# A change to a kernel

A Trainium2 kernel in raw Bass. Each change is traced through the code before it is run; then its result is given, and at the end why.

## The reference

~~~python
import numpy as np
import jax
import jax.numpy as jnp
def _softmax(x, axis=-1):
    return jax.nn.softmax(x, axis=axis)
def _gelu(x):
    return jax.nn.gelu(x, approximate=True)
def _silu(x):
    return jax.nn.silu(x)
def _sigmoid(x):
    return jax.nn.sigmoid(x)
def _layernorm(x, axis=-1, eps=1e-05):
    m = jnp.mean(x, axis=axis, keepdims=True)
    v = jnp.var(x, axis=axis, keepdims=True)
    return (x - m) / jnp.sqrt(v + eps)
def _scatter_add(tgt, idx, src, axis=0):
    return tgt.at[idx].add(src)
def _segment_sum(src, seg, n):
    return jax.ops.segment_sum(src, seg, n)
kernel_name = 'mk_gnn_resnorm_d2_gnn_r16_fe69d6'
def setup_inputs(seed: int=0):
    np.random.seed(seed)
    _w = jnp.asarray
    def _rec_inputs():
        import jax
        import jax.numpy as jnp
        _gk = jax.random.key(seed)
        x = -0.0004402 + 1 * jax.random.normal(jax.random.fold_in(_gk, 1), (6250, 16), jnp.float32)
        src = jax.random.randint(jax.random.fold_in(_gk, 2), (200000,), 0, 6250, jnp.int32)
        dst = jax.random.randint(jax.random.fold_in(_gk, 3), (200000,), 0, 6250, jnp.int32)
        _o = jnp.argsort(dst, stable=True)
        src = src[_o]
        dst = dst[_o]
        edge_attr_16 = -3.57403e-05 + 0.999761 * jax.random.normal(jax.random.fold_in(_gk, 12), (200000, 16), jnp.float32)
        return (x, src, dst, edge_attr_16)
    x, src, dst, edge_attr_16 = _rec_inputs()
    def _L0_gnn_setup():
        import jax, jax.numpy as jnp
        import numpy as np
        N_NODES = 1875
        N_EDGES = 18750
        IN_FEATS = 16
        OUT_FEATS = 16
        EDGE_DIM = 16
        key = jax.random.key(seed)
        ks = jax.random.split(key, 8)
        feat = jax.random.normal(ks[0], (N_NODES, IN_FEATS), dtype=jnp.float32)
        efeat = jax.random.normal(ks[1], (N_EDGES, EDGE_DIM), dtype=jnp.float32)
        W_msg = jax.random.normal(ks[2], (EDGE_DIM, IN_FEATS * OUT_FEATS), dtype=jnp.float32) * 0.1
        b_msg = jnp.zeros((IN_FEATS * OUT_FEATS,), dtype=jnp.float32)
        W_attn = jax.random.normal(ks[3], (EDGE_DIM, IN_FEATS * OUT_FEATS), dtype=jnp.float32) * 0.1
        b_attn = jnp.zeros((IN_FEATS * OUT_FEATS,), dtype=jnp.float32)
        src = jax.random.randint(ks[4], (N_EDGES,), 0, N_NODES, dtype=jnp.int32)
        dst = jax.random.randint(ks[5], (N_EDGES,), 0, N_NODES, dtype=jnp.int32)
        return {'feat': feat, 'efeat': efeat, 'W_msg': W_msg, 'b_msg': b_msg, 'W_attn': W_attn, 'b_attn': b_attn, 'src': src, 'dst': dst}
    _L0_gnn_all = _L0_gnn_setup()
    _L0_gnn_in = {k: v for k, v in _L0_gnn_all.items() if k in ('W_msg', 'b_msg', 'W_attn', 'b_attn')}
    del _L0_gnn_all
    def _L1_gnn_setup():
        import jax, jax.numpy as jnp
        import numpy as np
        N_NODES = 6250
        N_EDGES = 200000
        D_FEAT = 16
        key = jax.random.key(seed)
        k1, k2, k3 = jax.random.split(key, 3)
        x = jax.random.normal(k1, (N_NODES, D_FEAT), dtype=jnp.float32)
        edge_index = jax.random.randint(k2, (2, N_EDGES), 0, N_NODES, dtype=jnp.int64)
        edge_attr = jax.random.normal(k3, (N_EDGES, D_FEAT), dtype=jnp.float32)
        return {'x': x, 'edge_index': edge_index, 'edge_attr': edge_attr}
    _L1_gnn_all = _L1_gnn_setup()
    _L1_gnn_in = {k: v for k, v in _L1_gnn_all.items() if k in ()}
    del _L1_gnn_all
    return {'x': x, 'src': src, 'dst': dst, 'edge_attr_16': edge_attr_16, 'L0_gnn_W_msg': _L0_gnn_in['W_msg'], 'L0_gnn_b_msg': _L0_gnn_in['b_msg'], 'L0_gnn_W_attn': _L0_gnn_in['W_attn'], 'L0_gnn_b_attn': _L0_gnn_in['b_attn']}
def reference(x, src, dst, edge_attr_16, L0_gnn_W_msg, L0_gnn_b_msg, L0_gnn_W_attn, L0_gnn_b_attn):
    import jax
    import jax.numpy as jnp
    def _L0_gnn_ref(feat, efeat, W_msg, b_msg, W_attn, b_attn, src, dst):
        import jax, jax.numpy as jnp
        import numpy as np
        N_NODES = 1875
        N_EDGES = 18750
        IN_FEATS = 16
        OUT_FEATS = 16
        EDGE_DIM = 16
        N, in_f = feat.shape
        E = efeat.shape[0]
        w_m = (efeat @ W_msg + b_msg).reshape(E, in_f, -1)
        w_a = (efeat @ W_attn + b_attn).reshape(E, in_f, -1)
        h_src = feat[src][:, :, None]
        e1 = w_m * h_src
        e2 = w_a * h_src
        seg_max = jax.ops.segment_max(e2, dst, num_segments=N)
        ex = jnp.exp(e2 - seg_max[dst])
        denom = jax.ops.segment_sum(ex, dst, num_segments=N)
        attn = ex / denom[dst]
        ft = jax.ops.segment_sum(e1 * attn, dst, num_segments=N)
        return ft.sum(axis=1)
    def _L1_gnn_ref(x, edge_index, edge_attr):
        import jax, jax.numpy as jnp
        import numpy as np
        N_NODES = 6250
        N_EDGES = 200000
        D_FEAT = 16
        nb_node = x.shape[0]
        dst = edge_index[1]
        sums = jax.ops.segment_sum(edge_attr, dst, num_segments=nb_node)
        counts = jax.ops.segment_sum(jnp.ones((edge_attr.shape[0],), dtype=edge_attr.dtype), dst, num_segments=nb_node)
        denom = jnp.where(counts > 0, counts, jnp.ones_like(counts))
        return sums / denom[:, None]
    edge_index = jnp.stack([src, dst])
    x = _layernorm(x + _L0_gnn_ref(x, edge_attr_16, L0_gnn_W_msg, L0_gnn_b_msg, L0_gnn_W_attn, L0_gnn_b_attn, src, dst), axis=-1)
    x = _layernorm(x + _L1_gnn_ref(x, edge_index, edge_attr_16), axis=-1)
    return x
_drawn_inputs = setup_inputs
def setup_inputs(seed=0):
    import zlib
    import numpy as np
    out = dict(_drawn_inputs(seed))
    spreads = {'L0_gnn_b_msg': (0.0, 0.1), 'L0_gnn_b_attn': (0.0, 0.1)}
    factors = {}
    for name, (base, spread) in spreads.items():
        noise = np.random.default_rng([zlib.crc32(name.encode()), seed]).standard_normal(out[name].shape)
        drawn = base * np.exp(spread * noise) if base else spread * noise
        out[name] = jnp.asarray(drawn.astype(out[name].dtype))
    for name, factor in factors.items():
        out[name] = (out[name] * factor).astype(out[name].dtype)
    return out
~~~

## The kernel

This version passes the check below. Parts that the changes do not touch are left out, as marked.

~~~python
import concourse.bass as bass
from concourse import mybir
from contextlib import ExitStack
import math
N = 6250
E = 200000
L = 8
NC = 49
NP = 128 * NC
EB = 512
NB = 391
EC = 1563
# ... lines 13 to 17 left out
ARENA = 47878
RC = 240
NR = 128 * RC
RW = 64
# ... lines 22 to 24 left out
K = 100
# ... lines 26 to 41 left out
CAPS = [56, 45, 43, 41, 40, 40, 39, 38, 38, 37, 37, 36, 36, 36, 35, 35, 35, 34, 34, 34, 33, 33, 33, 32, 32, 32, 32, 31,
        31, 31, 30, 30, 30, 29, 29, 29, 28, 28, 28, 27, 27, 27, 26, 26, 25, 24, 24, 23, 21]
DEG = [c + c % 2 for c in CAPS]
BINS = 64
def sizes(d):
    return min((s for s in ([8] * e + [6] * f for e in range(9) for f in range(4)) if sum(s) == d), key=len)
GRP, FIRST, LAST = [], [], []
# ... lines 49 to 53 left out
NGR = len(GRP)
PAIR, FROM = [], []
# ... lines 56 to 83 left out
HMS = [g + 1 if GRP[g][0] == 0 else LAST[0] + 1 + GRP[g][0] for g in range(NGR)]
FINS = {USED[LAST[k]]: k for k in range(NC)}
NST = len(STEPS) + 4
def gnn_kernel(nc, xt, dst, src, ea, es, wc, cst, out):
    f32, bf16, i32 = mybir.dt.float32, mybir.dt.bfloat16, mybir.dt.int32
    ALU, ACT, AX = mybir.AluOpType, mybir.ActivationFunctionType, mybir.AxisListType
    RECD = nc.dram_tensor("rec_d", [EP, RW], i32, kind="Internal").ap()
    RTD = nc.dram_tensor("rt_d", [NR, 4], f32, kind="Internal").ap()
    NIDD = nc.dram_tensor("nid_d", [NR + 2], f32, kind="Internal").ap()
    E0D = nc.dram_tensor("e0_d", [NR], f32, kind="Internal").ap()
    CND = nc.dram_tensor("cn_d", [NR], f32, kind="Internal").ap()
    MKD = nc.dram_tensor("mk_d", [RC, MW], f32, kind="Internal").ap()
# ... lines 96 to 102 stand in the diff
        def sb(name, shape, dt=f32):
            return ctx.enter_context(nc.sbuf_tensor(name, shape, dt))
        def sem(name):
            return ctx.enter_context(nc.semaphore(name))
        AR = sb("AR", [128, ARENA])
        def arena(lowest=0):
            used = [lowest]
            def take(shape, dt=f32):
                size = math.prod(shape[1:])
                words = size // 2 if dt == bf16 else size
                lo = used[0]
                used[0] += words + words % 2
                assert used[0] <= ARENA, used[0]
                x = AR[0:shape[0], lo:lo + words]
                x = x if dt == f32 else x.bitcast(dt)
                dims = "abcd"[:len(shape) - 1]
                if len(shape) > 2:
                    x = x.rearrange(f"p ({' '.join(dims)}) -> p {' '.join(dims)}", **dict(zip(dims, shape[1:])))
                return x
            return take
        gen, reg = arena(), arena()
        prep = arena(ARENA - 32200)
        OH = prep([128, BINS, NC])
        CUM = prep([128, BINS, NC])
        KI = prep([128, NC], i32)
        KF = prep([128, NC])
        QFR = prep([128, NC])
# ... lines 130 to 136 stand in the diff
        FB = prep([128, NB])
        JK = prep([128, 512])
        WF = prep([17, 512])
        WD = prep([17, 512])
        FLW = prep([1, 512], bf16)
        WH = prep([17, 3, 512], bf16)
        WSQ = prep([17, 512])
        XL = prep([125, 800])
# ... lines 145 to 150 left out
        CS = sb("CS", [128, 884])
        IDN, TRI, E127 = CS[:, 0:128], CS[:, 128:256], CS[:, 256:257]
        NVAL, RID, IO8 = CS[:, 257:307], CS[:, 307:547], CS[:, 547:555]
        SENT, ONE = CS[0:1, 555:557], CS[0:1, 557:685]
        IOTA, CAPB = CS[:, 692:820], CS[:, 820:884]
        IDB = sb("IDB", [128, 128], bf16)
# ... lines 157 to 211 left out
        REC = gen([128, 4, L * RW])
        HM = gen([128, 2, L * 16])
        LT = sb("LT", [K, 3, L * 128], bf16)
# ... lines 215 to 238 left out
        FT, SA = (VALF[:, 16 * NC * k:16 * NC * k + 16 * NC].rearrange("p (c k) -> p c k", k=16) for k in range(2))
        XN = gen([128, NC, 16])
        Y = gen([128, NC, 16])
        Y2 = gen([128, NC, 16])
        ST = gen([128, 4, NC])
        RCN2 = gen([128, NC])
# ... lines 245 to 252 stand in the diff
        CM = reg([128, 2, NC])
        RRT = reg([128, 256])
        TPT = reg([128, 256])
# ... lines 256 to 277 stand in the diff
        PMB = PX[:, 0, :]
        PDN = PX[:, 1:3, :].rearrange("p b e -> p (b e)")
        PDR = PX[:, 2, :]
# ... lines 281 to 291 stand in the diff
        d_ro = [sem(f"d_ro{i}") for i in range(2)]
        d_bl = [sem(f"d_bl{i}") for i in range(8)]
        d_rec = [sem(f"d_rec{i}") for i in range(4)]
        d_mk = [sem(f"d_mk{i}") for i in range(3)]
        d_lt = [sem(f"d_lt{i}") for i in range(3)]
# ... lines 297 to 305 left out
        def fork(eng, regular, general):
            over = eng.alloc_register(f"over_{eng.engine.value}")
            eng.wait_ge(S["v_tot"], 1)
# ... lines 309 to 313 left out
        def hg_sem(g):
            return d_h[GRP[g][0] % 3][GRP[g][3]]
        def hg_count(g):
            k, j0, n, a = GRP[g]
            return 16 * sum(max(0, min(m, CAPS[x] - j)) for x, j, m, y in GRP[:g + 1] if x % 3 == k % 3 and y == a)
        def em(g, lo=0, hi=None):
            hi = GRP[g][2] if hi is None else hi
            return EMR[:, 512 * (AT[g] + lo):512 * (AT[g] + hi)]
        def feat(g, lo=0, hi=None):
# ... lines 323 to 330 stand in the diff
            sp.dma_start(CS[:, :], cst).then_inc(S["d_cs"], 16)
            sp.dma_start(FI[:, :], dst.rearrange("(b e) -> e b", e=EB)[0:1, :],
                         allow_slow_non_contiguous=True).then_inc(S["d_f"], 16)
            sp.dma_start(WF[:, :], wc).then_inc(S["d_w"], 16)
            sp.dma_start(XL[:, :], xt[0:N, :].rearrange("(p c) w -> p (c w)", p=125)).then_inc(S["d_x"], 16)
# ... lines 336 to 342 left out
            sp.wait_ge(S["v_w"], 2)
            sp.wait_ge(S["g_m"], 2)
            for k, part in enumerate((0, 0, 0, 1, 1, 2)):
                sp.dma_start(WS[16 * k:16 * k + 16, :], WH[0:16, part, :]).then_inc(S["d_w2"], 16)
            for k in range(3):
                sp.dma_start(WS[96 + k:97 + k, :], WH[16:17, k, :]).then_inc(S["d_w2"], 16)
            sp.dma_start(WS[99:100, :], FLW[:, :]).then_inc(S["d_w2"], 16)
            for q in range(2, NQE):
# ... lines 351 to 371 stand in the diff
                    sp.dma_start(out[p0 * NC:p1 * NC, :].rearrange("(p c) k -> p c k", c=NC), YB[p0:p1, :, :])\
                      .then_inc(S["d_out"], 16)
                sp.dma_start(out[127 * NC:N, :].unsqueeze(0), YB[127:128, 0:N - 127 * NC, :]).then_inc(S["d_out"], 16)
                sp.wait_ge(S["d_out"], 48)
            def general():
# ... lines 377 to 386 left out
                def record(q):
                    o, n = chunks[q]
                    sp.wait_ge(S["v_x3"], q + 1)
# ... lines 390 to 395 left out
                sp.wait_ge(S["g_b"], 8)
# ... lines 397 to 407 left out
                def mask(t):
# ... lines 409 to 411 left out
                    sp.dma_start(MK[:, t % 3, :], MKD[t:t + 1, :].broadcast_to([128, MW])).then_inc(d_mk[t % 3], 16)
                def copies(t):
                    if t >= 3:
                        sp.wait_ge(S["p_W"], 4 * (t - 3) + 4)
                    sp.dma_start(LT[99:100, t % 3, :], FLGD[t:t + 1, :]).then_inc(d_lt[t % 3], 16)
                    sp.wait_ge(S["a_T"], t + 1)
                    sp.dma_start(LT[48:80, t % 3, :], LT[0:32, t % 3, :]).then_inc(d_lt[t % 3], 16)
                    sp.dma_start(LT[80:96, t % 3, :], LT[0:16, t % 3, :]).then_inc(d_lt[t % 3], 16)
# ... lines 420 to 423 left out
                def masks(t, nt, pace):
# ... lines 425 to 431 left out
                    if t == 4:
                        sp.wait_ge(S["v_tr"], 12)
# ... lines 434 to 437 left out
                    if t == 6:
                        sp.wait_ge(S["d_fl"], 64)
                        for h in range(2):
                            for k in range(2):
                                sp.dma_start(FLG2[:, k, h, :], FLD[k:k + 1, :].broadcast_to([128, RC])).then_inc(S["d_fg"], 16)
                    if t == 8:
                        sp.dma_start(tiles[:, NS:RC, :], DI[:, :].unsqueeze(1).broadcast_to([128, RC - NS, DW])).then_inc(S["d_ini"], 16)
# ... lines 445 to 462 left out
                sp.dma_start(out[127 * NC:N, :].unsqueeze(0), Y2[127:128, 0:N - 127 * NC, :]).then_inc(S["d_out"], 16)
# ... lines 464 to 466 left out
        def _(g):
            g.memset(FLW[:, :], 0.0).then_inc(S["g_m"], 1)
            g.wait_ge(S["g_m"], 1)
            flv = FLW[:, :].rearrange("p (i a o) -> p i a o", a=2, o=16)
            g.memset(flv[:, :, 0, :], PADS).then_inc(S["g_m"], 1)
            g.memset(ONES[:, :], 1.0).then_inc(S["g_m"], 1)
            g.memset(LASTP[:, 0:1], 0.0).then_inc(S["g_m"], 1)
            g.wait_ge(S["g_m"], 4)
            g.memset(LT[96:99, :, :], 1.0).then_inc(S["g_m"], 1)
            g.wait_ge(S["g_m"], 5)
            g.memset(HGF[:, :], 0.0).then_inc(S["g_m"], 1)
            g.memset(NRM[:, :], 0.0).then_inc(S["g_m"], 1)
            dv = dst.rearrange("(b e) -> b e", e=EB)
            for c in range(50):
                g.wait_ge(S["v_q"], c // 5 + 1)
                if c >= 8:
                    g.wait_ge(S["v_blk"], c - 7)
                g.indirect_dma_start(BF[:, c % 8, :], None, dv,
                                     bass.IndirectOffsetOnAxis(ap=QI[:, c:c + 1], axis=0)).then_inc(d_bl[c % 8], 16)
            def regular():
                g.wait_ge(S["v_tab"], 1)
# ... lines 488 to 494 stand in the diff
                    g.indirect_dma_start(XE[:, lo:lo + 17 * DEG[k]], None, es,
                                         bass.IndirectOffsetOnAxis(ap=E0I[:, k:k + 1], axis=0)).then_inc(d_xe[k % 2], 16)
                def feats(k):
                    lo = 17 * roff[k % 2]
                    g.wait_ge(d_xe[k % 2], 16 * (k // 2 + 1))
                    if k >= 3:
                        g.wait_ge(S["v_mult"], FROM[LAST[k - 3] + 1])
                    for h in range(FIRST[k], LAST[k] + 1):
                        if h == FIRST[k] + 1 and k + 1 < NC:
                            runs_of(k + 1)
                        j0, n = GRP[h][1:3]
                        for j in range(j0, min(j0 + n, CAPS[k])):
                            g.indirect_dma_start(feat(h, j - j0, j - j0 + 1), None, xt,
                                                 bass.IndirectOffsetOnAxis(ap=XE[:, lo + 17 * j:lo + 17 * j + 1], axis=0))\
                             .then_inc(hg_sem(h), 16)
                def results(k):
                    g.wait_ge(S["a_out"], k + 1)
                    g.wait_ge(S["v_sa"], k + 1)
# ... lines 513 to 518 stand in the diff
                        results(k - 5)
                for k in range(NC - 5, NC):
                    results(k)
            def general():
                g.memset(M1[:, :], -1.0).then_inc(S["g_b"], 1)
                g.memset(DI[:, :], 0.0).then_inc(S["g_b"], 1)
                g.wait_ge(S["g_b"], 2)
                g.memset(DI[:, 0:256], 1.0).then_inc(S["g_b"], 1)
                g.memset(ZR[:, :], 0.0).then_inc(S["g_b"], 1)
                g.memset(CX[:, 0:1], -1.0).then_inc(S["g_b"], 1)
                g.memset(MC[:, :, :], 0.0).then_inc(S["g_b"], 1)
                g.memset(RSH[:, :, 0:1], 0.0).then_inc(S["g_b"], 1)
                g.memset(CSH[:, :, :, 0:1], 0.0).then_inc(S["g_b"], 1)
# ... lines 532 to 540 left out
                g.wait_ge(S["v_pc"], 1)
# ... lines 542 to 547 left out
                g.wait_ge(S["v_rr"], 3)
# ... lines 549 to 551 left out
                g.dma_start(NIDD[0:1].unsqueeze(0), SENT[:, 0:1]).then_inc(S["d_s1"], 16)
                g.dma_start(NIDD[NR + 1:NR + 2].unsqueeze(0), SENT[:, 1:2]).then_inc(S["d_s1"], 16)
# ... lines 554 to 560 left out
                g.wait_ge(S["v_tr"], 9)
                g.dma_start(MKD.rearrange("(h t) r -> t h r", h=2), MKT[:, :, :]).then_inc(S["d_mkd"], 16)
                g.wait_ge(S["v_rb"], 1)
                g.dma_start(FLGD.rearrange("(h t) (j r) -> t h j r", h=2, j=L), FLGT).then_inc(S["d_mkd"], 16)
                g.wait_ge(S["d_mkd"], 32)
                g.wait_ge(S["v_tr"], 18)
                def rows(t, cover):
# ... lines 568 to 570 left out
                    if t >= 4:
                        g.wait_ge(S["p_T"], t - 3)
                        g.wait_ge(S["v_hm"], t - 3)
                        g.wait_ge(S["v_ev"], t - 3)
# ... lines 575 to 584 left out
                g.wait_ge(S["v_gi"], 1)
# ... lines 586 to 596 left out
        def _(a):
            a.wait_ge(S["d_w"], 16)
            a.activation(WH[:, 0, :], WF[:, :], ACT.Copy).then_inc(S["a_w"], 1)
            a.wait_ge(S["v_w"], 1)
            a.activation(WH[:, 1, :], WD[:, :], ACT.Copy).then_inc(S["a_w"], 1)
            a.activation(WSQ[:, :], WF[:, :], ACT.Square).then_inc(S["a_sq"], 1)
            a.wait_ge(S["d_x"], 16)
            a.activation(XL[:, :], XL[:, :], ACT.Square).then_inc(S["a_sq"], 1)
            for q in range(NQE):
                n = min(QE, EC - QE * q)
                a.wait_ge(d_ea[q % 2], 16 * (q // 2 + 1))
                if q >= 2:
                    a.wait_ge(S["p_sq"], q - 1)
                a.activation(SQ[:, q % 2, 0:n, :], EAL[:, q % 2, 0:16 * n].rearrange("p (e w) -> p e w", w=16), ACT.Square)\
                 .then_inc(S["a_sq"], 1)
            def regular():
                def evac(g):
                    n = GRP[g][2]
# ... lines 615 to 621 stand in the diff
                        a.wait_ge(S["v_fin"], k)
                    a.activation(DNR, PDR, ACT.Copy).then_inc(S["a_dn"], 1)
                def invert(k):
                    a.wait_ge(S["a_dn"], k + 1)
                    a.activation(TPT, DNR[:, 0:256], ACT.Ln).then_inc(S["a_r"], 1)
                    a.wait_ge(S["a_r"], 2 * k + 1)
                    a.activation(RRT[:, :], TPT, ACT.Exp, scale=-1.0).then_inc(S["a_r"], 1)
                def result(k):
                    a.wait_ge(S["v_fin"], k + 1)
                    a.activation(OUTR[:, k, 0:16], FT2[:, k % 2, :], ACT.Copy, scale=POS[:, k:k + 1]).then_inc(S["a_out"], 1)
                def weights(g):
                    k, j0, n, x = GRP[g]
# ... lines 634 to 644 stand in the diff
                        x, w, shift = weights(c)
                        a.wait_ge(S["v_M"], GRP[c][0] + 1)
                        if c >= 1:
                            a.wait_ge(S["v_gm"], 2 * c)
                        a.activation(half(w), x[:, 0:w, :], ACT.Exp, bias=shift).then_inc(S["a_x"], 1)
                        a.wait_ge(S["a_x"], 2 * c + 1)
                        a.activation(x, x, ACT.Exp, bias=shift).then_inc(S["a_exp"], 1)
                    if c is not None:
                        a.wait_ge(S["a_exp"], c + 1)
                        a.wait_ge(S["v_gm"], 2 * c + 1)
                        a.activation(half(w), x[:, w:2 * w, :], ACT.Copy).then_inc(S["a_x"], 1)
                    if p is not None and p + 2 < NGR:
# ... lines 657 to 664 left out
            def general():
                def evac(t):
                    a.wait_ge(S["p_T"], t + 1)
                    if t >= 3:
                        a.wait_ge(S["p_W"], 4 * (t - 3) + 4)
                    a.activation(LT[0:48, t % 3, :], PTB[0:48, :], ACT.Copy).then_inc(S["a_T"], 1)
                def same(t):
# ... lines 672 to 675 left out
                    a.activation(U[:, t % 4, :], UA[:, :], ACT.Relu, bias=1.0, scale=-1.0).then_inc(S["a_u"], 1)
                    a.wait_ge(S["a_u"], 2 * t + 2)
                a.wait_ge(S["g_b"], 8)
                def product(t, j):
                    a.wait_ge(S["v_hm"], t + 1)
                    a.wait_ge(S["p_W"], 4 * t + 2)
                    for i in range(16):
                        x = a.activation(EM[:, t % 3, 512 * j + 32 * i:512 * j + 32 * i + 32],
                                         PW[:, j, 32 * i:32 * i + 32], ACT.Copy,
                                         scale=HM[:, t % 2, 16 * j + i:16 * j + i + 1])
                    x.then_inc(S["a_m"], 1)
                def sums(u):
                    a.wait_ge(S["p_sum"], u + 1)
                    if u >= 4:
                        a.wait_ge(d_st[u % 4], 16 * (u // 4))
                    a.activation(DNS[:, u % 4, :], PDN[:, 0:DW], ACT.Copy).then_inc(S["a_dn"], 1)
# ... lines 692 to 718 left out
                a.wait_ge(S["p_fx"], 1)
                a.activation(FXS[:, :, :], PW[0:120, :, :].rearrange("p (h b) w -> p h (b w)", h=2)[:, :, 0:DW], ACT.Copy)\
                 .then_inc(S["a_fx"], 1)
                for g in range(NG):
# ... lines 723 to 731 left out
                    a.activation(RR, LN, ACT.Exp, scale=-1.0).then_inc(S["a_r"], 1)
# ... lines 733 to 737 left out
        def _(pe):
            pe.wait_ge(S["d_cs"], 16)
            pe.wait_ge(S["v_p"], 1)
            pe.matmul(PMB[:, 0:NB], ONE, FF[:, :], start=True, stop=True).then_inc(S["p_f"], 1)
            pe.wait_ge(S["g_m"], 7)
            pe.wait_ge(S["a_sq"], 1)
            pe.matmul(PDR, ONES[0:17, :], WSQ[:, :], start=True, stop=True).then_inc(S["p_c"], 1)
            pe.wait_ge(S["v_id"], 1)
            for q in range(NQE):
                n = min(QE, EC - QE * q)
                pe.wait_ge(S["a_sq"], q + 3)
                for w in range(16):
                    i = pe.matmul(PW[:, q, 0:n], IDB[:, :], SQ[:, q % 2, 0:n, w], start=(w == 0), stop=(w == 15))
                i.then_inc(S["p_sq"], 1)
            pe.wait_ge(S["v_hist"], 1)
            pe.matmul(PMB[:, 0:BINS], TRI, CNTB[:, :], start=True, stop=True)
            pe.matmul(PMB[:, BINS:2 * BINS], ONES[:, :], CNTB[:, :], start=True, stop=True).then_inc(S["p_hist"], 1)
            pe.wait_ge(S["v_nrm"], 1)
            for x in range(2):
                i = pe.matmul(PDN[0:1, 128 * x:128 * x + 128], NRM[:, 4 + x:5 + x], IDN, start=True, stop=True)
            i.then_inc(S["p_v"], 1)
            def regular():
                for x, (c0, c1) in enumerate(CUTS):
                    pe.wait_ge(S["v_perm"], x + 1)
                    for c in range(c0, c1):
# ... lines 763 to 785 stand in the diff
                        lo = 128 * (PAIR[s][1] + j)
                        i = pe.matmul(PAIRS[s % 2][:, j, :], LT[:, g % 3, lo:lo + 128], WS[:, :], start=True, stop=True)
                    i.then_inc(S["p_W"], 1)
                def gsum(g, lo, hi):
                    k, j0, n, a = GRP[g]
                    for j in range(lo, min(hi, n)):
# ... lines 792 to 801 left out
                        if j == n - 1:
                            i.then_inc(S["p_g"], 1)
# ... lines 804 to 820 left out
            def general():
                pe.wait_ge(S["v_p"], 3)
                pe.matmul(PMB[:, 0:1], TRI, INC[:, NC - 1:NC], start=True, stop=True).then_inc(S["p_o"], 1)
                pe.wait_ge(S["v_p"], 4)
                pe.transpose(PMB[0:4, 0:128], F4[:, :, RC - 1], IDN).then_inc(S["p_x"], 1)
                pe.wait_ge(S["v_p"], 5)
                pe.transpose(PMB[:, 0:4], CX[:, 0:128], CS[0:4, 0:4]).then_inc(S["p_y"], 1)
                pe.wait_ge(S["d_tl"], 64)
                for h in range(2):
                    for k, a in enumerate((TN[:, :, 1:129], TE, TC)):
                        b = (PMB, PDN)[h]
                        pe.transpose(b[:, 128 * k:128 * k + 120], a[:, h, :], CS[0:120, 0:120]).then_inc(S["p_t"], 1)
                pe.wait_ge(S["d_w2"], 160)
                pe.wait_ge(S["v_id"], 1)
                def T(t):
                    pe.wait_ge(d_rec[t % 4], 16 * (t // 4 + 1))
                    if t >= 1:
                        pe.wait_ge(S["a_T"], t)
# ... lines 839 to 841 left out
                    i.then_inc(S["p_T"], 1)
                def W(t, k):
                    if k == 0:
                        pe.wait_ge(S["a_T"], t + 1)
                        pe.wait_ge(d_lt[t % 3], 48 * (t // 3 + 1))
# ... lines 847 to 854 left out
                    i.then_inc(S["p_W"], 1)
                def gsum(t, *slots):
                    for j in slots:
                        if j == 0:
# ... lines 859 to 861 left out
                            pe.matmul(PDN[:, 512:DW], U[:, t % 4, :], EV[:, t % 3, :], start=True, stop=True)\
                              .then_inc(S["p_S"], 1)
# ... lines 864 to 867 left out
                        if j == L - 1:
                            i.then_inc(S["p_sum"], 1)
                def products(t, nt, pace):
# ... lines 871 to 877 left out
                    if t < nt:
                        pe.wait_ge(S["v_rmax"], t + 1)
                        pe.transpose(PMB[:, 0:128], MX[:, 0:128], IDN)
                        pe.transpose(PMB[:, 128:256], MX[:, 128:256], IDN).then_inc(S["p_mT"], 1)
# ... lines 882 to 886 left out
                    if t < nt:
                        pe.wait_ge(S["v_scan"], 2 * t + 2)
                        pe.transpose(PMB[:, 256:384], MT[:, t % 2, 0:128], IDN)
                        pe.transpose(PMB[:, 384:512], MT[:, t % 2, 128:256], IDN).then_inc(S["p_MB"], 1)
# ... lines 891 to 896 left out
                pe.wait_ge(S["v_tr"], 18)
# ... lines 898 to 909 left out
                i.then_inc(S["p_lr"], 1)
# ... lines 911 to 916 left out
                i.then_inc(S["p_fx"], 1)
            fork(pe, regular, general)
        @block.vector
        def _(v):
            chain = [0]
            lk = ctx.enter_context(nc.semaphore("v_link"))
            def link(i):
                chain[0] += 1
                i.then_inc(lk, 1)
                v.wait_ge(lk, chain[0])
            v.wait_ge(S["d_cs"], 16)
            v.tensor_copy(IDB[:, :], IDN).then_inc(S["v_id"], 1)
            v.wait_ge(S["d_f"], 16)
            v.tensor_copy(FF[:, :], FI[:, :]).then_inc(S["v_p"], 1)
            v.wait_ge(S["a_w"], 1)
            v.tensor_tensor(WD[:, :], WF[:, :], WH[:, 0, :], ALU.subtract).then_inc(S["v_w"], 1)
            v.wait_ge(S["a_w"], 2)
            v.tensor_tensor(WH[:, 2, :], WD[:, :], WH[:, 1, :], ALU.subtract).then_inc(S["v_w"], 1)
            v.wait_ge(S["p_f"], 1)
            link(v.tensor_copy(FB[:, :], PMB[:, 0:NB]))
            for g5 in range(10):
# ... lines 938 to 942 left out
                v.tensor_copy(QI[:, s], QF[:, s]).then_inc(S["v_q"], 1)
            for c in range(50):
                v.wait_ge(d_bl[c % 8], 16 * (c // 8 + 1))
                v.tensor_scalar(JK[:, :], BF[:, c % 8, :], NVAL[:, c:c + 1], None, ALU.is_lt, ALU.add,
                                accum_out=CB[:, c:c + 1]).then_inc(S["v_blk"], 1)
                v.wait_ge(S["v_blk"], c + 1)
# ... lines 949 to 954 left out
            v.wait_ge(S["g_m"], 7)
            link(v.tensor_copy(LASTP[:, 1:BINS + 1], CUM[:, :, NC - 1]))
            v.tensor_tensor(CNTB[:, :], LASTP[:, 1:BINS + 1], LASTP[:, 0:BINS], ALU.subtract).then_inc(S["v_hist"], 1)
            for q in range(NQE):
                v.wait_ge(S["p_sq"], q + 1)
                i = v.tensor_reduce(NRM[:, q:q + 1], PW[:, q, 0:min(QE, EC - QE * q)], AX.X, ALU.max)
            link(i)
            v.wait_ge(S["a_sq"], 2)
            v.tensor_reduce(NRM[0:125, 5:6], XL[:, :], AX.X, ALU.max)
            link(v.tensor_reduce(NRM[:, 4:5], NRM[:, 0:NQE], AX.X, ALU.max))
            v.wait_ge(S["p_c"], 1)
            v.tensor_reduce(WID[:, 2:3], PX[0:1, 2, :], AX.X, ALU.max).then_inc(S["v_nrm"], 1)
            v.wait_ge(S["p_v"], 1)
# ... lines 968 to 970 left out
            v.wait_ge(S["p_hist"], 1)
# ... lines 972 to 977 left out
            v.scalar_tensor_tensor(TOT[:, :], SUF[0:1, 0:1], 128.0 * NC - 0.5, VIO[0:1, :], ALU.is_lt, ALU.add).then_inc(S["v_tot"], 1)
            common = chain[0]
            def regular():
# ... lines 981 to 995 left out
                for c0, c1 in CUTS:
                    m = c1 - c0
                    v.tensor_tensor(OHQ[:, c0:c1, :], QFR[:, c0:c1].unsqueeze(2).broadcast_to([128, m, 128]),
                                    IOTA.unsqueeze(1).broadcast_to([128, m, 128]), ALU.is_equal)
                    link(v.tensor_tensor(OHK[:, c0:c1, :], KF[:, c0:c1].unsqueeze(2).broadcast_to([128, m, NC]),
                                         IOTA[:, 0:NC].unsqueeze(1).broadcast_to([128, m, NC]), ALU.is_equal))
                    for x, val in enumerate((NVAL[:, 0:NC], SS[:, 0:NC], DG[:, :])):
                        i = v.tensor_tensor(RH[:, c0:c1, x, :], OHK[:, c0:c1, :],
                                            val[:, c0:c1].unsqueeze(2).broadcast_to([128, m, NC]), ALU.mult)
                    i.then_inc(S["v_perm"], 1)
                v.wait_ge(S["p_perm"], 1)
                v.tensor_copy(E0I, PDN[:, NC:2 * NC])
                v.tensor_copy(NODE, PDN[:, 0:NC])
# ... lines 1009 to 1039 stand in the diff
                        v.wait_ge(hg_sem(g), hg_count(g))
                    if lo == FIRST[k]:
                        v.wait_ge(S["v_ev"], k + 1)
                    n = sum(GRP[g][2] for g in range(lo, hi))
                    h = feat(lo, 0, n).rearrange("p (j i) -> p j i", i=16)
                    v.tensor_tensor(h, h, FLR2[:, k % 2, j0:j0 + n].unsqueeze(2).broadcast_to([128, n, 16]), ALU.max)\
                     .then_inc(S["v_hm"], 1)
                def mult(s):
                    g, j = PAIR[s]
                    k = GRP[g][0]
                    if j == 0:
                        v.wait_ge(S["v_hm"], HMS[g])
                        if OLD[g] is not None:
                            v.wait_ge(S["p_g"], OLD[g] + 1)
                    v.wait_ge(S["p_W"], s + 1)
                    w = PAIRS[s % 2].rearrange("p j (i c) -> p (j i) c", c=32)
                    hb = feat(g, j, j + 2).unsqueeze(2).broadcast_to([128, 32, 32])
                    x = s - FROM[FIRST[k]]
                    v.tensor_tensor_reduce(em(g, j, j + 2).rearrange("p (x c) -> p x c", c=32), w, hb, 1.0, LOW, ALU.mult, ALU.max,
                                           accum_out=MXC[:, k % 2, x:x + 1]).then_inc(S["v_mult"], 1)
                def collapse(k):
                    n = FROM[LAST[k] + 1] - FROM[FIRST[k]]
                    v.wait_ge(S["v_mult"], FROM[LAST[k] + 1])
                    link(v.tensor_reduce(CM[:, 0, k:k + 1], MXC[:, k % 2, 0:n], AX.X, ALU.max))
                    v.tensor_scalar(CM[:, 1, k:k + 1], CM[:, 0, k:k + 1], -1.0, None, ALU.mult).then_inc(S["v_M"], 1)
                def gm(g, h):
                    w = 8 * GRP[g][2]
                    v.wait_ge(S["a_x"], 2 * g + 1 + h)
                    y = em(g).rearrange("p (x a o) -> p x a o", a=2, o=16)[:, w * h:w * h + w, 1, :]
# ... lines 1069 to 1075 stand in the diff
                        v.wait_ge(S["a_out"], k - 1)
                    d = DNR
                    link(v.tensor_tensor(TPT, d[:, 0:256], RRT, ALU.mult))
                    link(v.scalar_tensor_tensor(TPT, TPT, 2.0, RRT, ALU.subtract, ALU.mult))
                    link(v.tensor_tensor(TPT, d[:, 256:512], TPT, ALU.mult))
                    v.tensor_reduce(FT2[:, k % 2, :], TPT.rearrange("p (i o) -> p o i", o=16), AX.X, ALU.add).then_inc(S["v_fin"], 1)
                def layernorm(k):
                    link(v.tensor_reduce(STN[:, 0, :], YA, AX.X, ALU.add))
                    link(v.tensor_scalar(STN[:, 3, :], STN[:, 0, :], 1.0 / 16, None, ALU.mult))
                    link(v.tensor_tensor(YC, YA, wide(STN[:, 3, :]), ALU.subtract))
                    link(v.tensor_tensor(YB, YC, YC, ALU.mult))
                    link(v.tensor_reduce(STN[:, 0, :], YB, AX.X, ALU.add))
# ... lines 1088 to 1135 left out
                v.wait_ge(S["d_yl"], 16)
# ... lines 1137 to 1139 left out
                layernorm(1).then_inc(S["v_ln"], 1)
            def general():
                chain[0] = common
                def diff(q):
                    n, x = chunks[q][1], RB[:, q % 2, :, 0:16]
                    v.wait_ge(d_xi[q % 2], 16 * (q // 2 + 1))
                    v.tensor_tensor(RB[:, q % 2, 0:n, 16:32], x[:, 0:n, :], x.bitcast(bf16)[:, 0:n, 1::2], ALU.subtract)\
                     .then_inc(S["v_x1"], 1)
                def low(q):
                    n, x = chunks[q][1], RB[:, q % 2, :, 16:32]
                    v.wait_ge(S["v_x1"], q + 1)
                    v.tensor_tensor(RB[:, q % 2, 0:n, 32:48], x[:, 0:n, :], x.bitcast(bf16)[:, 0:n, 1::2], ALU.subtract)\
                     .then_inc(S["v_x3"], 1)
# ... lines 1153 to 1159 left out
                v.wait_ge(S["g_b"], 8)
                i = v.tensor_tensor_scan(INC[:, :], NRW[:, :], ZR[:, 0:NC], 0.0, ALU.add, ALU.add)
                i.then_inc(S["v_p"], 2)
                v.wait_ge(S["v_p"], 3)
                link(v.tensor_tensor(T1[:, :], INC[:, :], NRW[:, :], ALU.subtract))
                v.wait_ge(S["p_o"], 1)
# ... lines 1166 to 1171 left out
                v.tensor_tensor(SI[:, :], T1[:, :], NV[:, :, 3], ALU.add).then_inc(S["v_pc"], 1)
# ... lines 1173 to 1188 left out
                v.tensor_copy(GI[:, :], G1[:, :]).then_inc(S["v_gi"], 1)
# ... lines 1190 to 1193 left out
                v.tensor_copy(CY[:, :], F4[:, :, RC - 1]).then_inc(S["v_p"], 1)
                v.wait_ge(S["p_x"], 1)
                link(v.tensor_copy(CT[:, :], PMB[0:4, 0:128]))
                v.tensor_tensor_scan(CX[:, 1:129], CT[:, :], CT[:, :], -1.0, ALU.max, ALU.max).then_inc(S["v_p"], 1)
                v.wait_ge(S["p_y"], 1)
# ... lines 1199 to 1204 left out
                v.tensor_scalar(RCN[:, :], R1[:, :], float(L), 0.0, ALU.min, ALU.max).then_inc(S["v_rr"], 1)
                v.wait_ge(S["v_rr"], 1)
                link(v.scalar_tensor_tensor(R1[:, :], R3[:, :], -1.0, R2[:, :], ALU.mult, ALU.mult))
                v.tensor_tensor(RE[:, :], R2[:, :], R1[:, :], ALU.add).then_inc(S["v_rr"], 1)
                v.scalar_tensor_tensor(RN[:, :], R3[:, :], float(N), F5[:, 0, :], ALU.mult, ALU.max).then_inc(S["v_rr"], 1)
                v.wait_ge(S["d_tl"], 64)
                mk = MKT[:, :, :].rearrange("t h (k r) -> t h k r", k=5)
                v.tensor_copy(mk[:, :, 0, :], TN[:, :, 1:129]).then_inc(S["v_tr"], 1)
                v.tensor_tensor(mk[:, :, 1, :], TN[:, :, 1:129], TN[:, :, 0:128], ALU.not_equal).then_inc(S["v_tr"], 1)
                v.tensor_tensor(mk[:, :, 3, :], TN[:, :, 1:129], TN[:, :, 2:130], ALU.not_equal).then_inc(S["v_tr"], 1)
                v.wait_ge(S["v_tr"], 3)
                v.tensor_scalar(mk[:, :, 1, :], mk[:, :, 1, :], BIG, None, ALU.mult).then_inc(S["v_tr"], 1)
                v.tensor_scalar(mk[:, :, 3, :], mk[:, :, 3, :], BIG, None, ALU.mult).then_inc(S["v_tr"], 1)
                v.wait_ge(S["v_tr"], 5)
                v.memset(mk[:, :, 1, 0:1], BIG).then_inc(S["v_tr"], 1)
                v.memset(mk[:, :, 3, 127:128], BIG).then_inc(S["v_tr"], 1)
                v.wait_ge(S["v_tr"], 7)
                v.tensor_copy(mk[:, :, 2, :], mk[:, :, 1, :]).then_inc(S["v_tr"], 1)
                v.tensor_copy(mk[:, :, 4, :], mk[:, :, 3, :]).then_inc(S["v_tr"], 1)
                v.tensor_tensor(FLT[:, :, 0:1], TN[:, :, 1:2], TN[:, :, 0:1], ALU.is_equal).then_inc(S["v_tr"], 1)
                v.tensor_tensor(FLT[:, :, 1:2], TN[:, :, 128:129], TN[:, :, 1:2], ALU.is_equal).then_inc(S["v_tr"], 1)
# ... lines 1226 to 1229 left out
                v.tensor_tensor(FLT[:, :, 1:2], FLT[:, :, 1:2], FLT[:, :, 0:1], ALU.mult).then_inc(S["v_tr"], 1)
# ... lines 1231 to 1234 left out
                        v.tensor_copy(a[:, 120 * h:120 * h + 120], b[:, 128 * k:128 * k + 120]).then_inc(S["v_tr"], 1)
# ... lines 1236 to 1238 left out
                v.tensor_scalar(VAL[:, :, :], INV[:, :, :], -1.0, 1.0, ALU.mult, ALU.add).then_inc(S["v_rb"], 1)
                v.wait_ge(S["v_rb"], 2)
                v.scalar_tensor_tensor(FLO[:, :, :], VAL[:, :, :], LOW, INV[:, :, :], ALU.mult, ALU.add).then_inc(S["v_rb"], 1)
# ... lines 1242 to 1249 left out
                def edges(t):
                    if t >= 3:
                        v.wait_ge(S["p_S"], t - 2)
                    ef = REC[:, t % 4, :].rearrange("p (j w) -> p j w", w=RW)[:, :, 0:16]
# ... lines 1254 to 1432 left out
~~~

## The check

Each version is built for the chip and then run in the instruction-level simulator with its race detector on. The run must end, and the outputs must be finite and agree with the reference within bounds. A version can fail by a data race, a semaphore race, a deadlock, NaN or inf, wrong values, a read of memory that it has not written, or a refusal by the build. The simulator fills memory that was never written with NaN and refuses most reads of bytes that still belong to an earlier tile. The race detector takes semaphore waits and drains, with what follows from them, as order. Queue order serves between TensorE's matmuls and transposes, except in the row-tile case below; on another engine it does not order a compute instruction's write after an earlier compute instruction's read, whatever the distance. It also counts as data races, when nothing orders them, two engines on one PSUM bank and 32-partition quadrant, reads included; two matmuls from different row tiles of one tiling mode into one bank and quadrant; and two Pool instructions in which different Q7 cores both read or both write the same 16 partitions, the cores being counted from each operand's start partition. A wait on an engine's compute instruction covers its earlier compute instructions. Most reads of SBUF or PSUM bytes last written under another tensor's name are refused, padding included.

## Change 1, to the kernel above

~~~diff
--- before.py
+++ after.py
@@ -96,7 +96,6 @@
     FLD = nc.dram_tensor("fl_d", [2, RC], f32, kind="Internal").ap()
     FLGD = nc.dram_tensor("flg_d", [RC, L * 128], bf16, kind="Internal").ap()
     YD = nc.dram_tensor("y_d", [NP, 32], f32, kind="Internal").ap()
-    FLD2 = nc.dram_tensor("fl2_d", [NC, BINS * 128], bf16, kind="Internal").ap()
     DTD = nc.dram_tensor("dt_d", [ZROW + 1, DW], f32, kind="Internal").ap()
     ctx = ExitStack()
     with ctx:
@@ -130,7 +129,6 @@
         OHK = prep([128, NC, NC])
         RH = prep([128, NC, 3, NC])
         OHQ = prep([128, NC, 128])
-        FLTW = prep([NC, BINS * 64])
         ONES = prep([128, 128])
         FI = prep([1, NB], i32)
         FF = prep([1, NB])
@@ -245,8 +243,9 @@
         hoff = [0, 16 * DEG[0], 16 * (DEG[0] + DEG[1])]
         HGF = reg([128, 16 * (DEG[0] + DEG[1] + DEG[2])])
         roff = [0, DEG[0]]
-        RCT = reg([128, DEG[0] + DEG[1], 48])
         XE = reg([128, 17 * (DEG[0] + DEG[1])], i32)
+        RM = reg([128, DEG[0], 16])
+        XP = reg([128, DEG[0] + DEG[1], K], bf16)
         VLD = reg([128, BINS])
         FLR2 = reg([128, 2, BINS])
         MXC = reg([128, 2, 28])
@@ -256,22 +255,20 @@
         DNR = reg([128, 512])
         FT2 = reg([128, 2, 16])
         OUTR = reg([128, NC, 32])
-        XNN = reg([128, NC, 16])
         RCG = reg([128, NC])
         DEGR = reg([128, NC])
         POS = reg([128, NC])
         NODE = reg([128, NC], i32)
         E0I = reg([128, NC], i32)
-        DEGT = reg([NC, 128])
         EMR = reg([128, RING * 512])
         YN = EMR[:, 0:32 * NC].rearrange("p (c w) -> p c w", w=32)
         YA, YB, YC = (EMR[:, 16 * NC * (2 + x):16 * NC * (3 + x)].rearrange("p (c w) -> p c w", w=16) for x in range(3))
         STN = EMR[:, 16 * NC * 5:16 * NC * 5 + 4 * NC].rearrange("p (x c) -> p x c", c=NC)
+        XNN = EMR[:, 16 * NC * 6:16 * NC * 7].rearrange("p (c w) -> p c w", w=16)
         SUF = sb("SUF", [128, BINS])
         CNTB = sb("CNTB", [128, BINS])
         LASTP = sb("LASTP", [128, BINS + 1])
         VIO = sb("VIO", [128, 1])
-        FLT2 = FLTW.bitcast(bf16).rearrange("p (j q) -> p j q", q=128)
         PW = ctx.enter_context(nc.psum_tensor("PW", [128, 4, 512], f32))
         PTB = ctx.enter_context(nc.psum_tensor("PTB", [128, L * 128], bf16))
         PX = ctx.enter_context(nc.psum_tensor("PX", [128, 3, 512], f32))
@@ -281,11 +278,11 @@
         PAIRS = [PW[:, 0:2, :], PW[:, 2:4, :]]
         EXP = PX[:, 0:2, :].rearrange("p b e -> p (b e)")
         names = """d_cs d_f d_w d_w2 d_sr d_i0 d_ini d_sc0 d_rl d_s1 d_tl d_mkd d_out d_xn d_fl d_fg d_lr d_fx
-            v_hm v_ev v_x1 v_x3 v_tot v_id v_hist v_perm v_tab v_degt v_flg v_low v_M v_sa v_ln v_p v_pc v_q v_blk v_rr v_tr v_rb v_w v_gi
+            v_hm v_ev v_x1 v_x3 v_tot v_id v_hist v_perm v_tab v_low v_M v_sa v_ln v_p v_pc v_q v_blk v_rr v_tr v_rb v_w v_gi
             v_mult v_tree v_rmax v_scan v_gm v_sub v_ex v_fx v_e v_var v_fin
-            p_f p_o p_x p_y p_t p_T p_W p_mT p_S p_MB p_sum p_lr p_fx p_hist p_perm p_deg p_g
+            p_f p_o p_x p_y p_t p_T p_W p_mT p_S p_MB p_sum p_lr p_fx p_hist p_perm p_g
             a_w a_T a_exp a_mc a_dn a_z a_u a_r a_m a_ex a_fx
-            g_m g_b d_flg d_sc d_x a_sq p_sq p_c p_v v_nrm a_x a_out d_y d_yl""".split()
+            g_m g_b d_sc d_x a_sq p_sq p_c p_v v_nrm a_x a_p a_out d_y d_yl""".split()
         S = {n: sem(n) for n in names}
         d_xi = [sem(f"d_xi{i}") for i in range(2)]
         d_hg = [sem(f"d_hg{i}") for i in range(2)]
@@ -323,8 +320,15 @@
             k, j0, n, a = GRP[g]
             hi = n if hi is None else hi
             return HGF[:, hoff[k % 3] + 16 * (j0 + lo):hoff[k % 3] + 16 * (j0 + hi)]
-        def rct(k):
-            return RCT[:, roff[k % 2]:roff[k % 2] + DEG[k], :]
+        def edge(k):
+            lo = 17 * roff[k % 2]
+            return XE[:, lo:lo + 17 * DEG[k]].bitcast(f32).rearrange("p (j w) -> p j w", w=17)[:, :, 1:17]
+        def part(k, lo, hi):
+            return XP[:, roff[k % 2]:roff[k % 2] + DEG[k], lo:hi]
+        def upper(x):
+            return x.bitcast(bf16)[:, :, 1::2]
+        def twice(x):
+            return x.unsqueeze(2).broadcast_to([128, x.shape[1], 2, 16])
         block = ctx.enter_context(nc.Block())
         @block.sync
         def _(sp):
@@ -351,21 +355,8 @@
                 sp.wait_ge(S["a_sq"], q + 1)
                 features(q)
             def regular():
-                sp.wait_ge(S["v_flg"], 1)
-                sp.dma_start(FLD2, FLT2.rearrange("p j q -> p (j q)")).then_inc(S["d_flg"], 16)
+                sp.wait_ge(S["d_y"], 16 * NC)
                 sp.dma_start(XNN, xt[0:NP, :].rearrange("(p c) k -> p c k", c=NC)).then_inc(S["d_xn"], 16)
-                sp.wait_ge(S["d_flg"], 16)
-                def copies(g):
-                    k, j0, n, a = GRP[g]
-                    if g >= 3:
-                        sp.wait_ge(S["p_W"], FROM[g - 2])
-                    sp.dma_start(LT[99:100, g % 3, 0:128 * n], FLD2[k:k + 1, 128 * j0:128 * (j0 + n)]).then_inc(d_lt[g % 3], 16)
-                    sp.wait_ge(S["a_T"], g + 1)
-                    sp.dma_start(LT[48:80, g % 3, 0:128 * n], LT[0:32, g % 3, 0:128 * n]).then_inc(d_lt[g % 3], 16)
-                    sp.dma_start(LT[80:96, g % 3, 0:128 * n], LT[0:16, g % 3, 0:128 * n]).then_inc(d_lt[g % 3], 16)
-                for g in range(NGR):
-                    copies(g)
-                sp.wait_ge(S["d_y"], 16 * NC)
                 sp.dma_start(YN[:, :, :], YD.rearrange("(p c) w -> p c w", c=NC)).then_inc(S["d_yl"], 16)
                 sp.wait_ge(S["v_ln"], 1)
                 for p0, p1 in ((0, 112), (112, 127)):
@@ -488,7 +479,9 @@
                 g.wait_ge(S["g_m"], 6)
                 def runs_of(k):
                     if k >= 2:
-                        g.wait_ge(S["v_ev"], k - 1)
+                        g.wait_ge(S["v_x1"], k - 1)
+                        g.wait_ge(S["v_sa"], k - 1)
+                        g.wait_ge(S["a_p"], 4 * (k - 2) + 3)
                         for h in range(FIRST[k - 2], LAST[k - 2] + 1):
                             g.wait_ge(hg_sem(h), hg_count(h))
                     lo = 17 * roff[k % 2]
@@ -513,6 +506,7 @@
                     g.indirect_dma_start(YD, bass.IndirectOffsetOnAxis(ap=NODE[:, k:k + 1], axis=0), OUTR[:, k, :], None)\
                      .then_inc(S["d_y"], 16)
                 runs_of(0)
+                g.memset(XP[:, :, 96:99], 1.0).then_inc(S["g_m"], 1)
                 for k in range(NC):
                     feats(k)
                     if k >= 5:
@@ -615,7 +609,7 @@
                     a.wait_ge(S["p_T"], g + 1)
                     if g >= 3:
                         a.wait_ge(S["p_W"], FROM[g - 2])
-                    a.activation(LT[0:48, g % 3, 0:128 * n], PTB[0:48, 0:128 * n], ACT.Copy).then_inc(S["a_T"], 1)
+                    a.activation(LT[:, g % 3, 0:128 * n], PTB[0:K, 0:128 * n], ACT.Copy).then_inc(S["a_T"], 1)
                 def sums(k):
                     a.wait_ge(S["p_g"], LAST[k] + 1)
                     if k >= 1:
@@ -634,11 +628,34 @@
                     return em(g).rearrange("p (x a o) -> p x a o", a=2, o=16)[:, :, 0, :], 8 * n, CM[:, 1, k:k + 1]
                 def half(w):
                     return EXP[:, 0:16 * w].rearrange("p (x o) -> p x o", o=16)
+                def first(k):
+                    d = DEG[k]
+                    a.wait_ge(S["v_ev"], k + 1)
+                    if k >= 2:
+                        a.wait_ge(S["p_T"], LAST[k - 2] + 1)
+                    a.activation(part(k, 99, 100), VLD[:, 0:d].unsqueeze(2), ACT.Relu, bias=1.0, scale=-1.0).then_inc(S["a_p"], 1)
+                    h = upper(edge(k))
+                    a.activation(part(k, 0, 96).rearrange("p j (x w) -> p j x w", x=2)[:, :, :, 0:16], twice(h), ACT.Copy)\
+                     .then_inc(S["a_p"], 1)
+                    a.activation(part(k, 80, 96), h, ACT.Copy).then_inc(S["a_p"], 1)
+                def second(k):
+                    a.wait_ge(S["v_x1"], k + 1)
+                    if k >= 2:
+                        a.wait_ge(S["p_T"], LAST[k - 2] + 1)
+                    a.activation(part(k, 0, 96).rearrange("p j (x w) -> p j x w", x=2)[:, :, :, 16:32], twice(upper(RM[:, 0:DEG[k], :])),
+                                 ACT.Copy).then_inc(S["a_p"], 1)
                 a.wait_ge(S["g_m"], 6)
+                first(0)
+                second(0)
                 evac(0)
                 evac(1)
                 for i in range(NST + 1):
                     p, c = STEPS[i] if i < len(STEPS) else (None, None)
+                    for k in range(1, NC):
+                        if p == FIRST[k] - 4:
+                            first(k)
+                        if p == FIRST[k] - 3:
+                            second(k)
                     if i - 2 in FINS:
                         sums(FINS[i - 2])
                     if c is not None:
@@ -763,23 +780,22 @@
                         i = pe.matmul(PDN[:, 0:3 * NC], OHQ[:, c, :], RH[:, c, :, :].rearrange("p v k -> p (v k)"),
                                       start=(c == 0), stop=(c == NC - 1))
                 i.then_inc(S["p_perm"], 1)
-                pe.wait_ge(S["v_tab"], 1)
-                pe.transpose(PMB[0:NC, 0:128], DEGR[:, :], IDN).then_inc(S["p_deg"], 1)
+                pe.wait_ge(S["g_m"], 8)
                 pe.wait_ge(S["d_w2"], 160)
                 pe.wait_ge(S["v_id"], 1)
                 def T(g):
                     k, j0, n, a = GRP[g]
                     pe.wait_ge(S["v_x3"], k + 1)
+                    pe.wait_ge(S["a_p"], 4 * k + 4)
                     if g >= 1:
                         pe.wait_ge(S["a_T"], g)
                     for j in range(n):
-                        i = pe.transpose(PTB[0:48, 128 * j:128 * j + 128], rct(k)[:, j0 + j, :].bitcast(bf16)[:, 1::2], IDB[:, :])
+                        i = pe.transpose(PTB[0:K, 128 * j:128 * j + 128], part(k, 0, K)[:, j0 + j, :], IDB[:, :])
                     i.then_inc(S["p_T"], 1)
                 def W(g, x):
                     s = FROM[g] + x
                     if x == 0:
                         pe.wait_ge(S["a_T"], g + 1)
-                        pe.wait_ge(d_lt[g % 3], 48 * (g // 3 + 1))
                     if s >= 2:
                         pe.wait_ge(S["v_mult"], s - 1)
                     for j in range(2):
@@ -1009,31 +1025,28 @@
                 v.tensor_copy(DEGR, PDN[:, 2 * NC:3 * NC]).then_inc(S["v_tab"], 1)
                 v.wait_ge(S["v_tab"], 1)
                 v.tensor_scalar(POS, DEGR, 0.0, None, ALU.is_gt)
-                v.wait_ge(S["p_deg"], 1)
-                link(v.tensor_scalar(DEGT, PMB[0:NC, 0:128], 1.0, None, ALU.max))
-                v.tensor_tensor(FLT2, DEGT.unsqueeze(1).broadcast_to([NC, BINS, 128]),
-                                IOTA[0:NC, 0:BINS].unsqueeze(2).broadcast_to([NC, BINS, 128]), ALU.is_le).then_inc(S["v_flg"], 1)
                 def valid(k):
                     d = DEG[k]
                     if k >= 2:
                         v.wait_ge(S["v_hm"], HMS[LAST[k - 2]])
+                    if k >= 1:
+                        v.wait_ge(S["a_p"], 4 * (k - 1) + 1)
                     link(v.tensor_scalar(VLD[:, 0:d], IOTA[:, 0:d], DEGR[:, k:k + 1], None, ALU.is_lt))
                     link(v.tensor_scalar(FLR2[:, k % 2, 0:d], VLD[:, 0:d], LOW, 1.0, ALU.mult, ALU.add))
-                    if k >= 2:
-                        v.wait_ge(S["p_T"], LAST[k - 2] + 1)
                     v.wait_ge(d_xe[k % 2], 16 * (k // 2 + 1))
-                    lo = 17 * roff[k % 2]
-                    ef = XE[:, lo:lo + 17 * d].bitcast(f32).rearrange("p (j w) -> p j w", w=17)[:, :, 1:17]
-                    v.tensor_tensor(rct(k)[:, :, 0:16], ef, VLD[:, 0:d].unsqueeze(2).broadcast_to([128, d, 16]), ALU.mult)\
+                    v.tensor_tensor(edge(k), edge(k), VLD[:, 0:d].unsqueeze(2).broadcast_to([128, d, 16]), ALU.mult)\
                      .then_inc(S["v_ev"], 1)
                 def diff(k):
                     v.wait_ge(S["v_ev"], k + 1)
-                    x = rct(k)[:, :, 0:16]
-                    v.tensor_tensor(rct(k)[:, :, 16:32], x, x.bitcast(bf16)[:, :, 1::2], ALU.subtract).then_inc(S["v_x1"], 1)
+                    if k >= 1:
+                        v.wait_ge(S["a_p"], 4 * k)
+                    v.tensor_tensor(RM[:, 0:DEG[k], :], edge(k), upper(edge(k)), ALU.subtract).then_inc(S["v_x1"], 1)
                 def low(k):
                     v.wait_ge(S["v_x1"], k + 1)
-                    x = rct(k)[:, :, 16:32]
-                    v.tensor_tensor(rct(k)[:, :, 32:48], x, x.bitcast(bf16)[:, :, 1::2], ALU.subtract).then_inc(S["v_x3"], 1)
+                    if k >= 2:
+                        v.wait_ge(S["p_T"], LAST[k - 2] + 1)
+                    x = RM[:, 0:DEG[k], :]
+                    v.tensor_tensor(part(k, 32, 48), x, upper(x), ALU.subtract).then_inc(S["v_x3"], 1)
                 def floors(lo, hi):
                     k, j0 = GRP[lo][0:2]
                     for g in range(lo, hi):
@@ -1069,7 +1082,7 @@
                     v.tensor_tensor(y, y, EXP[:, 0:16 * w].rearrange("p (x o) -> p x o", o=16), ALU.mult).then_inc(S["v_gm"], 1)
                 def mean(k):
                     v.wait_ge(S["v_ev"], k + 1)
-                    v.tensor_reduce(OUTR[:, k, 16:32], rct(k)[:, :, 0:16].rearrange("p j i -> p i j"), AX.X, ALU.add).then_inc(S["v_sa"], 1)
+                    v.tensor_reduce(OUTR[:, k, 16:32], edge(k).rearrange("p j i -> p i j"), AX.X, ALU.add).then_inc(S["v_sa"], 1)
                 def weigh(k):
                     v.wait_ge(S["a_r"], 2 * k + 2)
                     if k >= 2:
~~~

### Trace

**Step 1. Hunks in order.**
- `FLD2` (DRAM) is dropped.
- `FLTW` (prep, 4096 words) is dropped, and later prep tiles move down.
- `RCT` goes; `RM` [128,56,16] f32 and `XP` [128,102,100] bf16 arrive in reg.
- `XNN` moves into `EMR`; `DEGT` and `FLT2` go.
- Semaphores `v_degt v_flg p_deg d_flg` go; `a_p` arrives.
- Helpers `edge`, `part`, `upper`, `twice` replace `rct`.
- SP loses the flag DMA and the LT copies; the XNN load waits on `d_y`.
- Pool: `runs_of` waits on `v_x1`, `v_sa`, `a_p`; `XP[:, :, 96:99]` is memset (`g_m` 8).
- ACT: evac takes K=100 rows of `PTB`; `first` and `second` are added.
- PE: no degree transpose; T reads `XP`; W drops `d_lt`.
- DVE: flag table removed; `valid` works in place; `diff`, `low` and `mean` are rerouted.

**Step 2. Column layout.** The old LT rows were 0:48 hi/mid/low, 48:80 a copy of 0:32, 80:96 a copy of 0:16, 96:99 ones, 99 the flag. In `XP`, `first` writes 0:16 and 48:64, then 80:96; `second` writes 16:32 and 64:80; `low` writes 32:48; Pool writes 96:99; Relu writes 99. All 100 columns have one writer and match the `WS` rows. Slots run to DEG[k], both halves of `XP` are covered (56+46=102), and the shape [128,d,2,16] agrees on both sides of the copy.

**Step 3. Transpose legality.** A bf16 transpose of [128,100] gives `PTB[0:100]` with 128 columns per slot. Eight slots fill 2048 bytes, one bank. The count is even and every run starts on 4 bytes, so the paired writes the Trainium skill describes for PE transposes land where addressed. ACT reads them, and T(g) waits `a_T` g before overwriting. That is sound.

**Step 4. `XP` and `a_p` counts.** `first(k)` ends at 4k+3 and `second(k)` at 4k+4. T waits `4 * k + 4` and `v_x3` k+1. Trip k=0 needs 4 and 1. For k=2, `first`, `second` and `low` wait `p_T` at `LAST[0]+1`, so the reads of the shared half are finished. k=48 needs 196, and the T(LAST[46]) wait guards its writes. The ones are covered by `g_m` 8: FLW, PADS, ONES, LASTP, LT, HGF and NRM make seven, then `XP`.

**Step 5. Is `RM`, a single buffer, overwritten too early?** `diff(k)` waits `a_p` 4k, which covers ACT's `second(k-1)`. The DVE reader `low(k-1)` needs its own cover: `v_ev` k+1 comes from `valid(k)`, and a wait on it covers earlier DVE instructions. That holds if `valid(k)` is issued after `low(k-1)`; the calling order is in left-out lines.

**Step 6. `XE`.** Pool's load for k reuses k-2's half. Readers are `diff` (`v_x1` k-1), `mean` (`v_sa` k-1), ACT (`a_p` 4(k-2)+3) and the gathers (`hg_sem`). Each has a wait. The in-place multiply writes words 1 to 16 of each 17 and the gathers read word 0, so those bytes are disjoint.

**Step 7. `VLD`.** ACT's Relu reads it. `valid(k)` waits `4 * (k - 1) + 1`, exactly the count after that Relu. The DVE reader in `valid(k-1)` was waited for by `diff(k-1)` through `v_ev`.

**Step 8. Could the new waits form a cycle?** Groups of k=0 are seven eights, so FIRST[1]=7: `first(1)` runs at p=3, `second(1)` at p=4, evac(7) at p=5. T(7) needs `a_p` 8, already issued by then. `first(1)` needs `v_ev` 2, from `valid(1)`, which needs `a_p` 1 and `d_xe`. Pool issues `runs_of(1)` inside `feats(0)` at h=1. Nothing printed closes a cycle. `runs_of(k+1)` now needs `mean(k-1)`, whose place in the DVE schedule is left out, as is `STEPS`. Some risk remains.

**Step 9. Space and aliasing.** Reg changes by +896+5100-4896-784-128=188 words, some 750 bytes; the total cannot be formed because `RING` is left out. `XP` ends near word 10066, below prep's start at 15678. `EMR` overlaps prep, but its first write follows `p_W`, which follows the permutation matmuls and `d_w2`. `XNN` occupies EMR words 4704 to 5488 and is loaded after all `d_y`, hence after all groups; `STN` ends at 4116.

**Step 10. PMB without `p_deg`.** PE no longer waits on `v_tab` directly. `g_m` 8 follows `runs_of(0)`, which follows `v_tab`, so DVE's reads of PDN are still ordered.

**Step 11. Do the flags have the same values?** The old line is `v.tensor_scalar(DEGT, PMB[0:NC, 0:128], 1.0, None, ALU.max)` followed by `is_le`: flag 1 where max(deg,1) <= j. For degree 0, slot 0 had flag 0. The new flag is Relu(1 - (j < deg)): for degree 0, slot 0 has flag 1. Degrees of 1 or more agree.

Does degree 0 occur? Real nodes average 32 edges, so it is very unlikely there. But NP = 128*49 = 6272 and N = 6250, so 22 padding nodes sit in the last column, k=48. `POS` (`is_gt` 0) exists for such rows.

**Step 12. Following a padding node.** All of its slots have `VLD` 0, so its floor is 1 and h>=1. Its attention weight is now PADS plus the bias in every slot, where formerly slot 0 gave b_attn*h. `mult` takes its maximum over both halves, and the message half is b_msg*h, near zero, so `CM` stays near zero. Then exp(PADS*h - M) underflows to 0 in all 22 slots. PADS itself is left out, but it must vanish beside real terms.

The denominator in `DNR` is then 0, unless the left-out gsum lines add something. `a.activation(TPT, DNR[:, 0:256], ACT.Ln)` gives -inf and Exp with scale -1 gives +inf. In `weigh`, `d[:, 0:256]` times `RRT` is 0*inf = NaN. `result` scales by `POS` = 0, and NaN*0 stays NaN. `OUTR` is scattered into `YD` at padding rows and enters `YN`.

**Step 13. Does it reach the output?** Rows from 6250 on are in partition 127 past `N - 127 * NC`, and `out` excludes them. Layernorm reduces per row, so real rows stay clean. The NaN is therefore on the way, not in the output; it fails if intermediate values are watched.

**Step 14. Weighing.** Layout, counts and reuse waits close. The certain semantic difference is the lost max with 1, met at k=48 by 22 padding rows on every schedule. It points to inf and NaN in `RRT`, `TPT` and `OUTR`, unless PADS is mild or only outputs are checked. A cycle through the unseen DVE schedule ranks second. The riskiest access otherwise is the reuse of `RM`, closed by `v.wait_ge(S["v_ev"], k + 1)` for DVE's reader and `v.wait_ge(S["a_p"], 4 * k)` for ACT's. The forecast is non-finite values on the way, with real doubt.

Verdict before the run: it produces NaN or inf (chance of passing: 42 in 100).

### Result

The version produced NaN or inf.

~~~text
NonfiniteError: dt.float32@AR_set+10924:[[47878, 128], [1, 256]]_acted has 5632 nonfinite elements, 17.1875%
~~~

## Trying a fix

Steps 11 and 12 found it: offset 10924 is where the printed sizes put `DNR`, the 256 columns are the input of the `Ln`, and 5632 is 22 padding rows times 256. This repair keeps slot 0's flag 0 at degree 0, without touching the `VLD` that masks edges.

~~~diff
--- before.py
+++ after.py
@@ -508,4 +508,5 @@
                 runs_of(0)
                 g.memset(XP[:, :, 96:99], 1.0).then_inc(S["g_m"], 1)
+                g.memset(XP[:, 0:DEG[0] + 1:DEG[0], 99:100], 0.0).then_inc(S["g_m"], 1)
                 for k in range(NC):
                     feats(k)
@@ -634,5 +635,5 @@
                     if k >= 2:
                         a.wait_ge(S["p_T"], LAST[k - 2] + 1)
-                    a.activation(part(k, 99, 100), VLD[:, 0:d].unsqueeze(2), ACT.Relu, bias=1.0, scale=-1.0).then_inc(S["a_p"], 1)
+                    a.activation(part(k, 99, 100)[:, 1:d, :], VLD[:, 1:d].unsqueeze(2), ACT.Relu, bias=1.0, scale=-1.0).then_inc(S["a_p"], 1)
                     h = upper(edge(k))
                     a.activation(part(k, 0, 96).rearrange("p j (x w) -> p j x w", x=2)[:, :, :, 0:16], twice(h), ACT.Copy)\
@@ -781,5 +782,5 @@
                                       start=(c == 0), stop=(c == NC - 1))
                 i.then_inc(S["p_perm"], 1)
-                pe.wait_ge(S["g_m"], 8)
+                pe.wait_ge(S["g_m"], 9)
                 pe.wait_ge(S["d_w2"], 160)
                 pe.wait_ge(S["v_id"], 1)
~~~

The old flag was 0 in slot 0 for every degree. One Pool memset now puts that 0 at slots 0 and 56, the starts of both halves, and the Relu leaves them alone. `g_m` reaches 9 before the first T, `a_p` counts stay, and no space is added. The remaining risks are the stepped slice and faults the stop hid: the reuse of `RM` and a cycle through left-out DVE calls. Success is still the likelier outcome. Chance of passing: 80 in 100.

The patched version passed the check.

The run confirms the cause: with slot 0 restored to 0 the version passes, though it was not run on a chip. The patch cures the fault and gives up nothing that the change set out to do; it adds one Pool memset before the first T. Placing `DNR` by the printed sizes takes `HGF` as the first `reg` tile, which the left-out lines do not show. The three hunks were tested only together.

## Why change 1 failed

The rule comes from the code: each row's softmax needs one slot whose flag is 0. Before the change the clamp in `v.tensor_scalar(DEGT, PMB[0:NC, 0:128], 1.0, None, ALU.max)` supplied it, because `ALU.is_le` then gave slot 0 flag 0 at every degree. A constant 0 there is the same value, not a substitute.

On a chip (not run) the padding rows would be bad if `Ln` of 0 gives -inf there as it does in this run, but `0:N - 127 * NC` keeps them out of `out` and layernorm works per row. For these inputs only the checker objects. A real node of degree 0 would then be harmed, since `POS` 0 times NaN is NaN.

The trace in hindsight. The forecast was right. Steps 11 and 12 decided it, and both hold. Step 12 rested on the left-out value of `PADS` and the left-out gsum lines; the result bears out that the sum is zero there. It also shows that values on the way are watched, the doubt of step 13. Steps 5 and 8 rested on the left-out DVE calling order and `STEPS`. The patched version keeps the waits of both steps unchanged and passed, so neither the reuse of `RM` nor the feared cycle is a fault there.

To carry over. When a mask table is rebuilt by a new formula, evaluate old and new at degree 0, padding rows included. A clamp such as max with 1 may be what leaves a softmax row one live slot before its denominator reaches Ln.
